# A change to a kernel

A Trainium2 kernel in raw Bass. Each change is traced through the code before it is run; then its result is given, and at the end why.

## The inputs

From the reference program:

~~~python
kernel_name = 'mk_seq_preln_d1_jaxref_r4_f90dc3'
~~~

The reference program's inputs, by name, type and shape:

~~~text
L0_attn_x: float32 [4, 1024, 256]
L0_attn_time_maa_k: float32 [1, 1, 256]
L0_attn_time_maa_v: float32 [1, 1, 256]
L0_attn_time_maa_r: float32 [1, 1, 256]
L0_attn_time_maa_g: float32 [1, 1, 256]
L0_attn_time_decay: float32 [16, 1]
L0_attn_time_faaaa: float32 [16, 1]
L0_attn_Wr: float32 [256, 256]
L0_attn_Wk: float32 [256, 256]
L0_attn_Wv: float32 [256, 256]
L0_attn_Wg: float32 [256, 256]
L0_attn_Wo: float32 [256, 256]
L0_attn_ln_w: float32 [256]
L0_attn_ln_b: float32 [256]
L0_ffn_gate_w: float32 [8, 256]
L0_ffn_w1: float32 [8, 256, 896]
L0_ffn_w2: float32 [8, 896, 256]
L0_ffn_w3: float32 [8, 256, 896]
~~~

## The kernel

This version passes the check below. Parts that the changes do not touch are left out, as marked.

~~~python
from contextlib import ExitStack
import numpy as np
import concourse.bass as bass
from concourse import mybir
F32 = mybir.dt.float32
F32R = mybir.dt.float32r
I32 = mybir.dt.int32
U32 = mybir.dt.uint32
ALU = mybir.AluOpType
ACT = mybir.ActivationFunctionType
AX_X = mybir.AxisListType.X
P = 128
B, T, C = 4, 1024, 256
NTOK = B * T
H = 16
N = C // H
KT = C // P
Q = P
TPS = 2
W = TPS * Q
STEPS = NTOK // W
SPB = T // W
HG = 4
NG = H // HG
GPS = TPS * NG
# ... lines 26 to 28 left out
E = 8
F = 896
FT = F // P
CAP = T * 2 // E * 5 // 4
SLOTS = B * CAP
# ... lines 34 to 39 stand in the diff
    alone = {}
    def __init__(self, const, reg=None, least=0):
        self.const, self.reg, self.least = const, reg, least
    def __sub__(self, k):
        return At(self.const - k, self.reg, self.least)
    def __add__(self, k):
        return At(self.const + k, self.reg, self.least)
    def count(self, per=1, more=0):
        v = per * self.const + more
        return v if self.reg is None else self.reg * per + v
    def wait(self, eng, sem, per=1, more=0):
        v = self.count(per, more)
        if self.reg is None:
            if v > 0:
                eng.wait_ge(sem, v)
        else:
            assert per * (self.least + self.const) + more > 0
            eng.wait_ge(sem, v)
            if eng in At.alone:
                eng.sem_inc(At.alone[eng], 1)
    def valid(self, n):
        return self.reg is not None or 0 <= self.const < n
class Chain:
    def __init__(self, eng, sem):
        self.eng, self.sem, self.n = eng, sem, 0
    def add(self, ins):
        self.n += 1
        ins.then_inc(self.sem, 1)
    def sync(self):
        self.eng.wait_ge(self.sem, self.n)
    def link(self, ins):
        self.add(ins)
        self.sync()
# ... lines 73 to 77 left out
def build(nc, x, maa, decay_row, decay_ch, u_row, wrT, wkT, wvT, wgT, woT, lnw, lnb, gateT, w1, w2, w3, out):
    disp = nc.dram_tensor("disp", [E * SLOTS, ROW], F32).ap()
    persist = ExitStack()
    with persist:
        def tensors(ctx):
            def sb(name, shape, dt=F32):
                return ctx.enter_context(nc.sbuf_tensor(name, shape, dt))
            def ps(name, shape):
                return ctx.enter_context(nc.psum_tensor(name, shape, F32))
            return sb, ps
        sems = {}
        def sem(name):
            if name not in sems:
                sems[name] = persist.enter_context(nc.semaphore(name))
            return sems[name]
        At.alone = {nc.sync: sem("sp_waited"), nc.gpsimd: sem("pool_waited")}
        sb, _ = tensors(persist)
        NW = KT * F
        whi = [[sb(f"whi0_{m}", [P, NW], F32R) for m in range(3)]]
        wlo = [[sb(f"wlo0_{m}", [P, NW], F32R) for m in range(3)]]
        wraw = [sb(f"wraw{k}", [P, NW]) for k in range(2)]
# ... lines 99 to 111 stand in the diff
    gate_sb = sb("gate_sb", [P, KT, E])
    maa_sb = sb("maa_sb", [P, 4, KT])
# ... lines 114 to 124 left out
    tri = sb("tri", [P, P])
    ones = sb("ones", [P, P])
# ... lines 127 to 134 left out
    iota_e = sb("iota_e", [P, E])
    base_i = sb("base_i", [P, E], I32)
    base = sb("base", [P, E])
    tok = sb("tok", [P, NTOK // P], I32)
# ... lines 139 to 168 left out
    row = [sb(f"row{k}", [P, TPS, ROW]) for k in range(2)]
# ... lines 170 to 172 left out
    lexp = sb("lexp", [P, TPS, E])
    lsum = sb("lsum", [P, TPS])
    lrec = sb("lrec", [P, TPS])
    top = sb("top", [P, TPS, 8])
    topi = sb("topi", [P, TPS, 8], U32)
    topf = sb("topf", [P, TPS, 2])
    hot = [[sb(f"hot{k}_{r}", [P, TPS, E]) for k in range(2)] for r in range(2)]
    took = [sb(f"took{r}", [P, TPS, E]) for r in range(2)]
    before = [sb(f"before{r}", [P, TPS, E]) for r in range(2)]
    over = sb("over", [P, TPS, E])
# ... lines 183 to 189 stand in the diff
    pK = ps("pK", [P, 512])
    pA = ps("pA", [P, KT, W])
    pB = ps("pB", [P, KT, W])
    pS = [ps(f"pS{k}", [P, HG, Q]) for k in range(2)]
# ... lines 194 to 198 left out
    p_count = pS[0][:, 0, 0:TPS * E].rearrange("p (t e) -> p t e", t=TPS)
# ... lines 200 to 203 left out
    set_dve, set_pool, set_act = sem("set_dve"), sem("set_pool"), sem("set_act")
    empty_out = sem("empty_out")
# ... lines 206 to 213 left out
    att_done, attm_ready, intra_done = sem("att_done"), sem("attm_ready"), sem("intra_done")
    ysq_ready, ssum_done, gstd_ready, yn_ready = sem("ysq_ready"), sem("ssum_done"), sem("gstd_ready"), sem("yn_ready")
    z_ready, zg_ready, wo_done = sem("z_ready"), sem("zg_ready"), sem("wo_done")
    x1_ready, x1_out, stat2_ready, rstd2_ready = sem("x1_ready"), sem("x1_out"), sem("stat2_ready"), sem("rstd2_ready")
    xn2_ready, x2t_done, x2T_ready = sem("xn2_ready"), sem("x2t_done"), sem("x2T_ready")
# ... lines 219 to 224 stand in the diff
    def walk(eng, step, before={}):
        for s in range(-1, SPB):
            if s in before:
                before[s]()
            step(At(s))
        with eng.Fori(SPB, STEPS - SPB + 1, SPB) as s0:
# ... lines 231 to 236 stand in the diff
        def _(sp):
            sp.dma_start(x_sb[:, 0:TPS, :], x_view[0][:, 0:TPS, :]).then_inc(x_in, 16)
            sp.dma_start(maa_sb[:], maa).then_inc(const_in, 16)
            for k in range(5):
                sp.dma_start(w_sb[k][:], weights[k].rearrange("(k p) c -> p k c", p=P)).then_inc(const_in, 16)
            for dst, src in ((gate_sb, gateT.rearrange("(k p) e -> p k e", p=P)), (lnw_sb, lnw), (lnb_sb, lnb), (u_sb, u_row)):
                sp.dma_start(dst[:], src).then_inc(const_in, 16)
            sp.wait_ge(x_in, 16)
            sp.dma_start(x_sb[:, TPS:T // P, :], x_view[0][:, TPS:, :]).then_inc(x_in, 16)
            for b in range(1, B):
                sp.wait_ge(x_in, 16 * (b + 1))
                sp.dma_start(x_sb[:, b * T // P:(b + 1) * T // P, :], x_view[b]).then_inc(x_in, 16)
            def clear_table():
                sp.wait_ge(set_pool, 3)
                for e in range(E):
                    sp.dma_start(disp[e * SLOTS:(e + 1) * SLOTS, :].rearrange("(p t) c -> p (t c)", p=P),
                                 empty[:, :, :].rearrange("p t c -> p (t c)")).then_inc(empty_out, 16)
            def step(s):
                front, post = s, s - 2
                if post.valid(STEPS):
                    post.wait(sp, x1_ready, 1, 1)
                    post.wait(sp, x1_out, 16)
                    q = post.count()
                    dst = out_view[q] if post.reg is None else out_view[bass.ds(q, 1)].rearrange("o p t c -> p (o t) c")
                    sp.dma_start(dst, x1[post.const % 2][:]).then_inc(x1_out, 16)
                if front.valid(STEPS):
                    front.wait(sp, rT_ready, 1, 1)
                    front.wait(sp, att_done, GPS)
                    if front.const == 0 and front.reg is None:
# ... lines 266 to 272 stand in the diff
            chain = Chain(pool, pool_chain)
            chain.add(nc.gpsimd.memset(ones[:], 1.0))
            chain.add(nc.gpsimd.memset(mhalf[:], -0.5))
            chain.add(nc.gpsimd.iota(lag_i[:], pattern=[[1, Q]], base=-1, channel_multiplier=-1))
            chain.add(nc.gpsimd.iota(col_i[:], pattern=[[1, Q]], base=0, channel_multiplier=0))
            chain.link(nc.gpsimd.iota(rest_i[:], pattern=[[0, 1]], base=Q - 1, channel_multiplier=-1))
            nc.gpsimd.affine_select(out=ident[:], in_=ones[:], compare_op=ALU.is_equal, fill=0.0,
                                    base=0, pattern=[[1, P]], channel_multiplier=-1).then_inc(set_pool, 1)
            def tables():
# ... lines 282 to 287 left out
                chain.add(nc.gpsimd.affine_select(out=tri[:], in_=ones[:], compare_op=ALU.is_ge, fill=0.0,
                                                  base=0, pattern=[[1, P]], channel_multiplier=-1))
                chain.sync()
                bd = blockdiag[:].rearrange("p (g n) -> p g n", n=N)
                chain.link(nc.gpsimd.affine_select(out=bd, in_=bd, compare_op=ALU.is_ge, fill=0.0,
                                                   base=0, pattern=[[-N, P // N], [0, N]], channel_multiplier=1))
                chain.link(nc.gpsimd.affine_select(out=bd, in_=bd, compare_op=ALU.is_ge, fill=0.0,
                                                   base=N - 1, pattern=[[N, P // N], [0, N]], channel_multiplier=-1))
                chain.reset()
                pool.wait_ge(set_act, 2)
                nc.gpsimd.affine_select(out=dmask[:], in_=dmask[:], compare_op=ALU.is_gt, fill=0.0,
                                        base=0, pattern=[[0, H], [1, Q]], channel_multiplier=-1).then_inc(set_pool, 1)
            def empty_rows():
                chain.link(nc.gpsimd.memset(empty[:], 0.0))
                chain.add(nc.gpsimd.tensor_copy(empty[:, :, ROW - 1].bitcast(I32), empty_i[:]))
# ... lines 303 to 314 stand in the diff
                    chain.link(nc.gpsimd.tensor_scalar(var1[:], mv1[:, :, 1], LN_EPS, None, ALU.add))
                    nc.gpsimd.tensor_tensor(rstd1[:], var1[:], mhalf[:, 0:TPS], ALU.pow).then_inc(rstd1_ready, 1)
                if front.valid(STEPS):
# ... lines 318 to 320 left out
                    pool.wait_ge(set_pool, 1)
# ... lines 322 to 325 left out
                if post.valid(STEPS):
                    post.wait(pool, stat2_ready, 1, 1)
                    pool.wait_ge(set_pool, 1)
                    chain.link(nc.gpsimd.tensor_scalar(var2[:], mv2[:, :, 1], LN_EPS, None, ALU.add))
                    nc.gpsimd.tensor_tensor(rstd2[:], var2[:], mhalf[:, 0:TPS], ALU.pow).then_inc(rstd2_ready, 1)
                if front.valid(STEPS):
                    front.wait(pool, intra_done, GPS)
                    front.wait(pool, rT_ready, 1, 1)
# ... lines 334 to 350 stand in the diff
        @block.scalar
        def _(act):
            for dst, src in ((lam_row, decay_row), (lam_ch, decay_ch)):
                nc.scalar.dma_start(dst[:], src).then_inc(decay_in, 16)
            act.wait_ge(decay_in, 32)
# ... lines 356 to 363 left out
            nc.scalar.activation(sdecay[:], lam_ch[:], ACT.Exp, scale=float(Q)).then_inc(set_act, 1)
            def step(s):
                front, att, post, send = s, s - 1, s - 2, s - 3
                if front.valid(STEPS):
# ... lines 368 to 370 left out
                    nc.scalar.copy(xT[front.const % 2][:, :, 1:], pX[:]).then_inc(xT_ready, 1)
                if send.valid(STEPS):
                    send.wait(act, lsub_ready, 1, 1)
                    nc.scalar.activation(lexp[:], lsub[:], ACT.Exp).then_inc(lexp_ready, 1)
# ... lines 375 to 388 left out
                if front.valid(STEPS):
                    front.wait(act, proj_done[1], 1, 1)
                    front.wait(act, att_done, GPS)
                    nc.scalar.copy(kT[:], pB[:]).then_inc(kT_ready, 1)
                if post.valid(STEPS):
                    post.wait(act, x2t_done, 1, 1)
                    post.wait(act, logit_done)
                    nc.scalar.copy(x2T[:], pO_ch).then_inc(x2T_ready, 1)
                if front.valid(STEPS):
                    front.wait(act, proj_done[2], 1, 1)
                    front.wait(act, intra_done, GPS)
# ... lines 400 to 404 left out
                if att.valid(STEPS):
                    att.wait(act, yn_ready, 1, 1)
                    att.wait(act, zg_ready)
                    for k in range(KT):
# ... lines 409 to 415 stand in the diff
            dve.wait_ge(set_pool, 1)
            chain.link(nc.vector.tensor_copy(lag[:], lag_i[:]))
# ... lines 418 to 424 left out
            nc.vector.tensor_scalar(lam_row[:], lam_row[:], 1.0e30, -1.0, ALU.min, ALU.mult).then_inc(set_dve, 1)
# ... lines 426 to 429 left out
            def center_v():
# ... lines 431 to 435 left out
                nc.vector.tensor_tensor(wv4, wv4, vmean[:].unsqueeze(2).to_broadcast([P, KT * H, N]), ALU.subtract).then_inc(set_dve, 1)
                chain.reset()
            def bonus():
# ... lines 439 to 441 left out
                for h in range(H):
                    ins = nc.vector.scalar_tensor_tensor(dmask[:, h, :], ident[:], u_sb[:, h:h + 1], dmask[:, h, :],
# ... lines 444 to 451 left out
            def mixing(s, k):
                s.wait(dve, proj_done[k])
                for c in range(KT):
                    ins = nc.vector.scalar_tensor_tensor(mix[k][:, c, :], diff[:, c, :], maa_sb[:, k, c:c + 1],
                                                         xT[s.const % 2][:, c, 1:], ALU.mult, ALU.add)
                ins.then_inc(mix_ready[k], 1)
            def step(s):
                nxt, front, att, post, send = s + 1, s, s - 1, s - 2, s - 3
                par_f, par_p, par_s = front.const % 2, post.const % 2, send.const % 2
                def mask_scores(g):
                    att.wait(dve, att_done, GPS, g + 1)
                    att.wait(dve, intra_done, GPS, g - 3)
                    q = g % NG
                    nc.vector.tensor_tensor(attm[g % 4][:], pS[g % 2][:], dmask[:, q * HG:(q + 1) * HG, :],
                                            ALU.mult).then_inc(attm_ready, 1)
                def next_state(c):
# ... lines 468 to 474 left out
                    chain.link(nc.vector.tensor_tensor(kvm[:], p_kv[:, c], blockdiag[:].unsqueeze(1).to_broadcast([P, KT, P]), ALU.mult))
                    for k in range(KT):
# ... lines 477 to 488 stand in the diff
                        dve.wait_ge(x_in, 16 * (nxt_b + 2 if nxt.const else 1))
                        xa = x_sb[:, nxt.const * TPS:(nxt.const + 1) * TPS, :]
# ... lines 491 to 529 left out
                if o:
                    post.wait(dve, wo_done, 1, 1)
                    post.wait(dve, x1_out, 16, -16)
                    xs = post.count(TPS)
                    src = x_sb[:, xs:xs + TPS, :] if post.reg is None else x_sb[:, bass.ds(xs, TPS), :]
                    nc.vector.tensor_tensor(x1[par_p][:], src, pO_tok, ALU.add).then_inc(x1_ready, 1)
                    post.wait(dve, x1_ready, 1, 1)
# ... lines 537 to 540 left out
                if a:
                    for g in range(NG, GPS):
                        mask_scores(g)
                if f:
                    mixing(front, 1)
                if o:
                    post.wait(dve, rstd2_ready, 1, 1)
                    post.wait(dve, stat2_ready, 1, 1)
                    post.wait(dve, sent, 16 * 2 * TPS, -16 * 2 * TPS)
                    post.wait(dve, x2t_done, 1, -1)
                    for t in range(TPS):
                        ins = nc.vector.tensor_scalar(row[par_p][:, t, 0:C], x1[par_p][:, t, :], mv2[:, t, 0:1],
                                                      rstd2[:, t:t + 1], ALU.subtract, ALU.mult)
# ... lines 554 to 589 stand in the diff
                    nc.vector.tensor_tensor(yn[:], pY[:], yn[:], ALU.mult).then_inc(yn_ready, 1)
                if f:
                    front.wait(dve, kt_done, 1, 1)
                    front.wait(dve, kv_done)
                    nc.vector.tensor_tensor(k_dec[:].rearrange("p t (h n) -> p t h n", n=N),
# ... lines 595 to 615 stand in the diff
        def _(pe):
            pe.wait_ge(set_pool, 1)
# ... lines 618 to 626 left out
            def group_norm(att, front):
# ... lines 628 to 631 left out
                for k in range(KT):
                    ins = nc.tensor.matmul(pX[:, k, :], blockdiag[:], ysq[:, k, :], start=True, stop=True)
# ... lines 634 to 641 stand in the diff
                    front.wait(pe, xT_ready)
                    for t in range(TPS):
                        for c in range(KT):
                            ins = nc.tensor.transpose(pX[:, c, t * Q:(t + 1) * Q], xn[:, t, c * P:(c + 1) * P], ident[:])
# ... lines 646 to 712 left out
                if post.valid(STEPS):
                    post.wait(pe, xn2_ready, 1, 1)
                    for t in range(TPS):
# ... lines 716 to 730 stand in the diff
                    for t in range(TPS):
                        for c in range(KT):
# ... lines 733 to 742 left out
                if post.valid(STEPS):
                    post.wait(pe, x2T_ready, 1, 1)
                    if att.valid(STEPS):
                        att.wait(pe, attm_ready, GPS, GPS)
# ... lines 747 to 752 left out
def phase_b(nc, sb, ps, ctx, sem, ident, whi, wlo, wraw, w1, w2, w3, disp, out):
    CW = max(n for _, n in CHUNKS) * P
    xtok = sb("xtok", [P, ST, ROW])
# ... lines 756 to 764 left out
    ysb = [sb(f"ysb{k}", [P, C]) for k in range(NY)]
    p1 = [ps(f"p1_{k}", [P, CW]) for k in range(2)]
# ... lines 767 to 773 stand in the diff
    weight_ready, index_ready = sem("weight_ready"), sem("index_ready")
    h_done, gated_ready, hid_ready = sem("h_done"), sem("gated_ready"), sem("hid_ready")
    hh_ready, hl_ready = sem("hh_ready"), sem("hl_ready")
    ffn_done, ysb_ready = sem("ffn_done"), sem("ysb_ready")
    added = [sem(f"added{k}") for k in range(NY)]
# ... lines 779 to 786 stand in the diff
    def pair(e):
        u = e.const % 2
        return e - u, u
    def walk(step):
        return step
# ... lines 792 to 799 left out
    def banks():
        for c, (t0, n) in enumerate(CHUNKS):
            if n * P * KT <= 512:
                yield c, range(KT), range(t0, t0 + n)
# ... lines 804 to 809 stand in the diff
    def bank_of(i, n):
        _, ks, ts = BANKS[i]
        w = len(ts) * P
        src = pt[n % 2][:, 0:len(ks) * w].rearrange("p (k s) -> p k s", k=len(ks))
        cut = (slice(None), slice(ks[0], ks[-1] + 1), slice(ts[0] * P, ts[0] * P + w))
        return src, cut
    def added_before(eng, e, more):
        even, u = pair(e)
        for r in range(NY):
            n = len(range(r, ST * u + more, NY))
            even.wait(eng, added[r], 16 * ST // NY, 16 * n)
    with nc.Block() as block:
        @block.sync
        def _(sp):
# ... lines 824 to 863 stand in the diff
                    if t == ST - 3 and (e + 1).valid(E):
                        keep_index(e + 1)
            run(pool, step)
# ... lines 867 to 880 stand in the diff
                e.wait(act, turned, TB, i + 1)
                nc.scalar.copy(xh[cut], src).then_inc(xh_ready, 1)
            def gate(e, c, f):
                k = (pair(e)[1] * HPE + c * FT + f) % 2
# ... lines 885 to 888 left out
            def hidden_hi(e, c, f):
# ... lines 890 to 895 left out
                nc.scalar.copy(hh[(u * NCH + c) % 2][:, f, 0:w], hid[k][:, 0:w]).then_inc(hh_ready, 1)
            def scale_out(e, t):
                j = ST * pair(e)[1] + t
                even, u = pair(e)
                e.wait(act, ffn_done, ST, t + 1)
                e.wait(act, weight_ready, 1, 1)
# ... lines 902 to 936 stand in the diff
                    for i in todo[:2]:
                        turn_hi(nxt, i)
# ... lines 939 to 942 left out
            def free_hidden(eng, e, c):
                n = c - 2 if c >= 2 else c - 2 + NCH
                past = e if c >= 2 else e - 1
                t0, cnt = CHUNKS[n]
                past.wait(eng, ffn_done, ST, t0 + cnt)
# ... lines 948 to 965 stand in the diff
                nc.vector.tensor_scalar(weight[e.const % 2][:], src, 1.0, None, ALU.mult).then_inc(weight_ready, 1)
                e.wait(dve, weight_ready, 1, 1)
                dve.sem_inc(rows_used, 1)
            def hidden_value(e, c, f):
# ... lines 970 to 973 left out
                nc.vector.tensor_tensor(hid[k][:, 0:w], gated[k][:, 0:w], p3[k][:, 0:w], ALU.mult).then_inc(hid_ready, 1)
            def hidden_lo(e, c, f):
# ... lines 976 to 980 left out
                nc.vector.tensor_tensor(hl[s][:, f, 0:w], hid[k][:, 0:w], hh[s][:, f, 0:w].bitcast(F32),
                                        ALU.subtract).then_inc(hl_ready, 1)
            def hidden(e, c):
                for f in range(FT):
                    hidden_value(e, c, f)
# ... lines 986 to 1004 stand in the diff
                    keep_weight(nxt)
            run(dve, step)
        @block.tensor
        def _(pe):
# ... lines 1009 to 1015 stand in the diff
                    for b, t in enumerate(ts):
                        ins = nc.tensor.transpose(src[:, a, b * P:(b + 1) * P], xtok[:, t, k * P:(k + 1) * P], ident[:])
                ins.then_inc(turned, 1)
            def up(e, c):
                u = pair(e)[1]
# ... lines 1021 to 1027 stand in the diff
                    e.wait(pe, hid_ready, HPE, c * FT + f - 1)
                    for m, dst in ((0, p1[k]), (1, p3[k])):
                        for kt in range(KT):
                            wcut = slice(kt * F + f * P, kt * F + (f + 1) * P)
# ... lines 1032 to 1036 left out
            def down(e, t):
                u = pair(e)[1]
                c = next(i for i, (t0, n) in enumerate(CHUNKS) if t0 <= t < t0 + n)
# ... lines 1040 to 1046 stand in the diff
                for f in range(FT):
                    a, b = hh[s][:, f, off:off + P], hl[s][:, f, off:off + P]
                    cut = slice(f * C, (f + 1) * C)
                    nc.tensor.matmul(py[j % 2][:, 0:C], a, hi[:, cut], start=(f == 0), stop=False)
# ... lines 1051 to 1059 left out
            def step(e):
                nxt = e + 1
# ... lines 1062 to 1082 left out
    att = "L0_attn_"
# ... lines 1084 to 1102 left out
~~~

## The check

Each version is built for the chip and then run in the instruction-level simulator with its race detector on. The run must end, and the outputs must be finite and agree with the reference within bounds. A version can fail by a data race, a semaphore race, a deadlock, NaN or inf, wrong values, a read of memory that it has not written, or a refusal by the build. The simulator fills memory that was never written with NaN and refuses most reads of bytes that still belong to an earlier tile. The race detector takes semaphore waits and drains, with what follows from them, as order. Queue order serves between TensorE's matmuls and transposes, except in the row-tile case below; on another engine it does not order a compute instruction's write after an earlier compute instruction's read, whatever the distance. It also counts as data races, when nothing orders them, two engines on one PSUM bank and 32-partition quadrant, reads included; two matmuls from different row tiles of one tiling mode into one bank and quadrant; and two Pool instructions in which different Q7 cores both read or both write the same 16 partitions, the cores being counted from each operand's start partition. A wait on an engine's compute instruction covers its earlier compute instructions. Most reads of SBUF or PSUM bytes last written under another tensor's name are refused, padding included.

## Change 1, to the kernel above

~~~diff
--- before.py
+++ after.py
@@ -34,6 +34,8 @@
 ST = SLOTS // P
 ROW = C + E + 1
 DROP = 1.0e6
+WP = 4
+WPC = KT * F // WP
 CHUNKS = [(0, 4), (4, 4), (8, 2)]
 NCH = len(CHUNKS)
 class At:
@@ -99,13 +101,17 @@
         ident = sb("ident", [P, P])
         with ExitStack() as ctx:
             phase_a(nc, *tensors(ctx), ctx, sem, ident, x, maa, decay_row, decay_ch, u_row,
-                    (wrT, wkT, wvT, wgT, woT), lnw, lnb, gateT, disp, out)
+                    (wrT, wkT, wvT, wgT, woT), lnw, lnb, gateT, disp, out, whi[0], wlo[0], wraw, (w1, w3))
         with ExitStack() as ctx:
             sb2, ps2 = tensors(ctx)
             whi.append([sb2(f"whi1_{m}", [P, NW], F32R) for m in range(3)])
             wlo.append([sb2(f"wlo1_{m}", [P, NW], F32R) for m in range(3)])
             phase_b(nc, sb2, ps2, ctx, sem, ident, whi, wlo, wraw, w1, w2, w3, disp, out)
-def phase_a(nc, sb, ps, ctx, sem, ident, x, maa, decay_row, decay_ch, u_row, weights, lnw, lnb, gateT, disp, out):
+def expert_views(w1, w3, w2):
+    return [w1.rearrange("e (k p) f -> e p k f", p=P), w3.rearrange("e (k p) f -> e p k f", p=P),
+            w2.rearrange("e (j p) c -> e p j c", p=P) if w2 is not None else None]
+def phase_a(nc, sb, ps, ctx, sem, ident, x, maa, decay_row, decay_ch, u_row, weights, lnw, lnb, gateT, disp, out,
+            whi, wlo, wraw, first_w):
     x_sb = sb("x_sb", [P, (STEPS + 1) * TPS, C])
     w_sb = [sb(f"w_sb{k}", [P, KT, C]) for k in range(5)]
     WR, WK, WV, WG, WO = w_sb
@@ -183,7 +189,7 @@
     slotf = sb("slotf", [P, TPS, E])
     pick = [sb(f"pick{k}", [P, TPS, E]) for k in range(2)]
     slot_k = sb("slot_k", [P, 2, TPS])
-    slot_i = sb("slot_i", [P, 2, TPS], I32)
+    slot_i = [sb(f"slot_i{k}", [P, 2, TPS], I32) for k in range(2)]
     mixt = sb("mixt", [P, KT, W])
     pX = ps("pX", [P, KT, W])
     pO = ps("pO", [P, 512])
@@ -219,6 +225,8 @@
     logit_done, lsub_ready, lexp_ready, took_ready = sem("logit_done"), sem("lsub_ready"), sem("lexp_ready"), sem("took_ready")
     count_done, slot_ready, sent = sem("count_done"), sem("slot_ready"), sem("sent")
     dve_chain, pool_chain = sem("dve_chain"), sem("pool_chain")
+    w_in = [sem(f"w_in{k}") for k in range(2)]
+    whi_ready, wlo_ready = sem("whi_ready"), sem("wlo_ready")
     NCONST = 5 + 5
     x_view = x.rearrange("(b t p) c -> b p t c", b=B, p=P)
     out_view = out[0:NTOK, :].rearrange("(s t p) c -> s p t c", t=TPS, p=P)
@@ -231,6 +239,8 @@
             for j in range(SPB):
                 step(At(j, s0, SPB))
         for s in range(STEPS, STEPS + 3):
+            if s in before:
+                before[s]()
             step(At(s))
     with nc.Block() as block:
         @block.sync
@@ -266,7 +276,11 @@
                         sp.wait_ge(set_dve, 1)
                     for h in range(HPB):
                         sp.dma_start(r_heads[h * N:(h + 1) * N, :, h, :], rT[h * N:(h + 1) * N, :, :]).then_inc(heads_ready, 16)
-            walk(sp, step, {1: clear_table})
+            def first_weights():
+                for m in range(2):
+                    sp.dma_start(wraw[m][:].rearrange("p (k f) -> p k f", k=KT),
+                                 expert_views(*first_w, None)[m][0]).then_inc(w_in[m], 16)
+            walk(sp, step, {1: clear_table, STEPS: first_weights})
             sp.wait_ge(x1_out, 16 * STEPS)
         @block.gpsimd
         def _(pool):
@@ -303,12 +317,25 @@
                 chain.link(nc.gpsimd.memset(x_sb[:, STEPS * TPS:, :], 0.0))
                 chain.reset()
                 nc.gpsimd.engine_nop().then_inc(set_pool, 1)
+            def scatter(send):
+                send.wait(pool, slot_ready, 1, 1)
+                if send.reg is None and send.const == 0:
+                    pool.wait_ge(empty_out, 16 * E)
+                pool.wait_ge(set_pool, 1)
+                for k in range(2):
+                    for t in range(TPS):
+                        nc.gpsimd.indirect_dma_start(
+                            disp, bass.IndirectOffsetOnAxis(ap=slot_i[send.const % 2][:, k, t:t + 1], axis=0),
+                            row[send.const % 2][:, t, :], None,
+                            bounds_check=E * SLOTS - 1, oob_is_err=False).then_inc(sent, 16)
             def step(s):
                 nxt, front, post, send = s + 1, s, s - 2, s - 3
                 if post.valid(STEPS):
                     post.wait(pool, wo_done)
                     post.wait(pool, z_ready, 1, 1)
                     nc.gpsimd.tensor_tensor(zg[:], z[:], gT[post.const % 2][:], ALU.mult).then_inc(zg_ready, 1)
+                if s.reg is None and s.const == STEPS + 1:
+                    scatter(send - 1)
                 if nxt.valid(STEPS):
                     nxt.wait(pool, stat1_ready, 1, 1)
                     pool.wait_ge(set_pool, 1)
@@ -334,17 +361,15 @@
                     nc.gpsimd.tensor_tensor(
                         r_dec[:].rearrange("p k (t i) -> p k t i", i=Q), rT[:].rearrange("p k (t i) -> p k t i", i=Q),
                         rdecay[:].unsqueeze(2).to_broadcast([P, KT, TPS, Q]), ALU.mult).then_inc(rdec_ready, 1)
-                if send.valid(STEPS):
-                    send.wait(pool, slot_ready, 1, 1)
-                    if send.reg is None and send.const == 0:
-                        pool.wait_ge(empty_out, 16 * E)
-                    pool.wait_ge(set_pool, 1)
-                    for k in range(2):
-                        for t in range(TPS):
-                            nc.gpsimd.indirect_dma_start(
-                                disp, bass.IndirectOffsetOnAxis(ap=slot_i[:, k, t:t + 1], axis=0),
-                                row[send.const % 2][:, t, :], None,
-                                bounds_check=E * SLOTS - 1, oob_is_err=False).then_inc(sent, 16)
+                if send.valid(STEPS) and s.const != STEPS:
+                    scatter(send)
+                if s.reg is None and s.const == STEPS:
+                    for m in range(2):
+                        for q in range(WP):
+                            cut = slice(q * WPC, (q + 1) * WPC)
+                            pool.wait_ge(whi_ready, WP * m + q + 1)
+                            nc.gpsimd.tensor_tensor(wlo[m][:, cut], wraw[m][:, cut], whi[m][:, cut].bitcast(F32),
+                                                    ALU.subtract).then_inc(wlo_ready, 1)
                 chain.reset()
             walk(pool, step, {0: tables, 1: empty_rows})
             pool.wait_ge(sent, 16 * 2 * TPS * STEPS)
@@ -409,7 +434,13 @@
                         ins = nc.scalar.activation(z[:, k, :], yn[:, k, :], ACT.Identity,
                                                    scale=lnw_sb[:, k:k + 1], bias=lnb_sb[:, k:k + 1])
                     ins.then_inc(z_ready, 1)
-            walk(act, step)
+            def first_high():
+                for m in range(2):
+                    act.wait_ge(w_in[m], 16)
+                    for q in range(WP):
+                        cut = slice(q * WPC, (q + 1) * WPC)
+                        nc.scalar.copy(whi[m][:, cut], wraw[m][:, cut]).then_inc(whi_ready, 1)
+            walk(act, step, {STEPS: first_high})
         @block.vector
         def _(dve):
             chain = Chain(dve, dve_chain)
@@ -477,12 +508,61 @@
                         ins = nc.vector.scalar_tensor_tensor(new[:, k, :], old[:, k, :], sdecay[:, k:k + 1], kvm[:, k, :],
                                                              ALU.mult, ALU.add)
                     ins.then_inc(state_ready, 1)
+                def route():
+                    send.wait(dve, lexp_ready, 1, 1)
+                    prob = row[par_s][:, :, C:C + E]
+                    chain.link(nc.vector.reduce_sum(lsum[:], lexp[:], axis=AX_X))
+                    chain.link(nc.vector.reciprocal(lrec[:], lsum[:]))
+                    ts = send.count(TPS)
+                    src = tok[:, ts:ts + TPS] if send.reg is None else tok[:, bass.ds(ts, TPS)]
+                    chain.add(nc.vector.tensor_copy(row[par_s][:, :, ROW - 1].bitcast(I32), src))
+                    chain.link(nc.vector.tensor_tensor(prob, lexp[:], lrec[:].unsqueeze(2).to_broadcast([P, TPS, E]), ALU.mult))
+                    for t in range(TPS):
+                        chain.add(nc.vector.max(top[:, t, :], prob[:, t, :]))
+                    chain.sync()
+                    for t in range(TPS):
+                        chain.add(nc.vector.max_index(topi[:, t, :], top[:, t, :], prob[:, t, :]))
+                    chain.sync()
+                    chain.link(nc.vector.tensor_copy(topf[:], topi[:, :, 0:2]))
+                    for k in range(2):
+                        chain.add(nc.vector.tensor_tensor(hot[par_s][k][:], iota_e[:].unsqueeze(1).to_broadcast([P, TPS, E]),
+                                                          topf[:, :, k:k + 1].to_broadcast([P, TPS, E]), ALU.is_equal))
+                    chain.sync()
+                    send.wait(dve, count_done)
+                    chain.link(nc.vector.tensor_tensor(took[par_s][:], hot[par_s][0][:], hot[par_s][1][:], ALU.add))
+                    nc.vector.tensor_tensor(before[par_s][:, 1, :], before[par_s][:, 0, :], took[par_s][:, 0, :],
+                                            ALU.add).then_inc(took_ready, 1)
+                    following = before[1 - par_s][:, 0, :]
+                    if send.const % SPB == SPB - 1:
+                        chain.add(nc.vector.memset(following, 0.0))
+                    else:
+                        send.wait(dve, took_ready, 1, 1)
+                        chain.add(nc.vector.tensor_tensor(following, before[par_s][:, 1, :], took[par_s][:, 1, :], ALU.add))
+                def slots():
+                    send.wait(dve, count_done, 1, 1)
+                    if send.const % SPB == 0 and not (send.reg is None and send.const == 0):
+                        chain.link(nc.vector.tensor_scalar(base[:], base[:], float(CAP), None, ALU.add))
+                    chain.add(nc.vector.tensor_scalar(over[:], p_count, float(CAP), DROP, ALU.is_gt, ALU.mult))
+                    chain.link(nc.vector.tensor_tensor(slotf[:], p_count, base[:].unsqueeze(1).to_broadcast([P, TPS, E]), ALU.add))
+                    chain.link(nc.vector.tensor_tensor(slotf[:], slotf[:], over[:], ALU.add))
+                    for k in range(2):
+                        chain.add(nc.vector.tensor_tensor(pick[k][:], slotf[:], hot[par_s][k][:], ALU.mult))
+                    chain.sync()
+                    for k in range(2):
+                        chain.add(nc.vector.reduce_sum(slot_k[:, k, :], pick[k][:], axis=AX_X))
+                    chain.sync()
+                    if send.reg is None:
+                        send.wait(dve, sent, 16 * 2 * TPS, -16 * 2 * TPS)
+                    nc.vector.tensor_copy(slot_i[par_s][:], slot_k[:]).then_inc(slot_ready, 1)
                 a, f, o, r = att.valid(STEPS), front.valid(STEPS), post.valid(STEPS), send.valid(STEPS)
                 if r:
                     send.wait(dve, logit_done, 1, 1)
                     chain.link(nc.vector.reduce_max(lmax[:], p_logit, axis=AX_X))
                     nc.vector.tensor_tensor(lsub[:], p_logit, lmax[:].unsqueeze(2).to_broadcast([P, TPS, E]),
                                             ALU.subtract).then_inc(lsub_ready, 1)
+                    if not (a or f):
+                        route()
+                        slots()
                 if nxt.valid(STEPS):
                     if nxt.reg is None:
                         nxt_b = nxt.const // SPB
@@ -554,36 +634,8 @@
                     ins.then_inc(xn2_ready, 1)
                 if f:
                     mixing(front, 2)
-                if r:
-                    send.wait(dve, lexp_ready, 1, 1)
-                    prob = row[par_s][:, :, C:C + E]
-                    chain.link(nc.vector.reduce_sum(lsum[:], lexp[:], axis=AX_X))
-                    chain.link(nc.vector.reciprocal(lrec[:], lsum[:]))
-                    ts = send.count(TPS)
-                    src = tok[:, ts:ts + TPS] if send.reg is None else tok[:, bass.ds(ts, TPS)]
-                    chain.add(nc.vector.tensor_copy(row[par_s][:, :, ROW - 1].bitcast(I32), src))
-                    chain.link(nc.vector.tensor_tensor(prob, lexp[:], lrec[:].unsqueeze(2).to_broadcast([P, TPS, E]), ALU.mult))
-                    for t in range(TPS):
-                        chain.add(nc.vector.max(top[:, t, :], prob[:, t, :]))
-                    chain.sync()
-                    for t in range(TPS):
-                        chain.add(nc.vector.max_index(topi[:, t, :], top[:, t, :], prob[:, t, :]))
-                    chain.sync()
-                    chain.link(nc.vector.tensor_copy(topf[:], topi[:, :, 0:2]))
-                    for k in range(2):
-                        chain.add(nc.vector.tensor_tensor(hot[par_s][k][:], iota_e[:].unsqueeze(1).to_broadcast([P, TPS, E]),
-                                                          topf[:, :, k:k + 1].to_broadcast([P, TPS, E]), ALU.is_equal))
-                    chain.sync()
-                    send.wait(dve, count_done)
-                    chain.link(nc.vector.tensor_tensor(took[par_s][:], hot[par_s][0][:], hot[par_s][1][:], ALU.add))
-                    nc.vector.tensor_tensor(before[par_s][:, 1, :], before[par_s][:, 0, :], took[par_s][:, 0, :],
-                                            ALU.add).then_inc(took_ready, 1)
-                    following = before[1 - par_s][:, 0, :]
-                    if send.const % SPB == SPB - 1:
-                        chain.add(nc.vector.memset(following, 0.0))
-                    else:
-                        send.wait(dve, took_ready, 1, 1)
-                        chain.add(nc.vector.tensor_tensor(following, before[par_s][:, 1, :], took[par_s][:, 1, :], ALU.add))
+                if r and (a or f):
+                    route()
                 if a:
                     att.wait(dve, gstd_ready, 1, 1)
                     chain.link(nc.vector.reciprocal(yn[:], yn[:]))
@@ -595,21 +647,8 @@
                                             pK_tok.rearrange("p t (h n) -> p t h n", n=N),
                                             kdecay[:].unsqueeze(1).unsqueeze(3).to_broadcast([P, TPS, H, N]),
                                             ALU.mult).then_inc(kdec_ready, 1)
-                if r:
-                    send.wait(dve, count_done, 1, 1)
-                    if send.const % SPB == 0 and not (send.reg is None and send.const == 0):
-                        chain.link(nc.vector.tensor_scalar(base[:], base[:], float(CAP), None, ALU.add))
-                    chain.add(nc.vector.tensor_scalar(over[:], p_count, float(CAP), DROP, ALU.is_gt, ALU.mult))
-                    chain.link(nc.vector.tensor_tensor(slotf[:], p_count, base[:].unsqueeze(1).to_broadcast([P, TPS, E]), ALU.add))
-                    chain.link(nc.vector.tensor_tensor(slotf[:], slotf[:], over[:], ALU.add))
-                    for k in range(2):
-                        chain.add(nc.vector.tensor_tensor(pick[k][:], slotf[:], hot[par_s][k][:], ALU.mult))
-                    chain.sync()
-                    for k in range(2):
-                        chain.add(nc.vector.reduce_sum(slot_k[:, k, :], pick[k][:], axis=AX_X))
-                    chain.sync()
-                    send.wait(dve, sent, 16 * 2 * TPS)
-                    nc.vector.tensor_copy(slot_i[:], slot_k[:]).then_inc(slot_ready, 1)
+                if r and (a or f):
+                    slots()
                 chain.reset()
             walk(dve, step, {0: center_v, 1: bonus, 2: lambda: dve.wait_ge(set_pool, 3)})
         @block.tensor
@@ -634,8 +673,20 @@
                 ins.then_inc(ssum_done, 1)
             def step(s):
                 front, att, post, send = s, s - 1, s - 2, s - 3
+                def count(send):
+                    if send.valid(STEPS):
+                        send.wait(pe, took_ready, 1, 1)
+                        if att.valid(STEPS):
+                            att.wait(pe, attm_ready, GPS, GPS)
+                        send.wait(pe, slot_ready)
+                        r = send.const % 2
+                        cnt = pS[0][:, 0, 0:TPS * E]
+                        nc.tensor.matmul(cnt, tri[:], took[r][:].rearrange("p t e -> p (t e)"), start=True, stop=False)
+                        nc.tensor.matmul(cnt, ones[:], before[r][:].rearrange("p t e -> p (t e)"), start=False, stop=True).then_inc(count_done, 1)
                 if s.reg is None and s.const == 1:
                     pe.wait_ge(set_pool, 2)
+                if not att.valid(STEPS):
+                    count(send)
                 if front.valid(STEPS):
                     front.wait(pe, xn_ready, 1, 1)
                     front.wait(pe, gstd_ready, 1, -1)
@@ -716,15 +767,8 @@
                         for c in range(KT):
                             ins = nc.tensor.transpose(pO_ch[:, c, t * Q:(t + 1) * Q], row[post.const % 2][:, t, c * P:(c + 1) * P], ident[:])
                     ins.then_inc(x2t_done, 1)
-                if send.valid(STEPS):
-                    send.wait(pe, took_ready, 1, 1)
-                    if att.valid(STEPS):
-                        att.wait(pe, attm_ready, GPS, GPS)
-                    send.wait(pe, slot_ready)
-                    r = send.const % 2
-                    cnt = pS[0][:, 0, 0:TPS * E]
-                    nc.tensor.matmul(cnt, tri[:], took[r][:].rearrange("p t e -> p (t e)"), start=True, stop=False)
-                    nc.tensor.matmul(cnt, ones[:], before[r][:].rearrange("p t e -> p (t e)"), start=False, stop=True).then_inc(count_done, 1)
+                if att.valid(STEPS):
+                    count(send)
                 if front.valid(STEPS):
                     front.wait(pe, mix_ready[2], 1, 1)
                     front.wait(pe, rT_ready, 1, 1)
@@ -767,7 +811,7 @@
     p3 = [ps(f"p3_{k}", [P, CW]) for k in range(2)]
     py = [ps(f"py{k}", [P, 512]) for k in range(2)]
     pt = [ps(f"pt{k}", [P, 512]) for k in range(2)]
-    rows_in, rows_used = sem("rows_in"), sem("rows_used")
+    rows_in, rows_used = [sem(f"rows_in{k}") for k in range(2)], sem("rows_used")
     w_in = [sem(f"w_in{k}") for k in range(2)]
     whi_ready, wlo_ready = sem("whi_ready"), sem("wlo_ready")
     turned, xh_ready, xl_ready = sem("turned"), sem("xh_ready"), sem("xl_ready")
@@ -779,8 +823,7 @@
     HPE = NCH * FT
     TB = 2 * NCH - 1
     rows_view = disp.rearrange("(e p t) c -> e p (t c)", e=E, p=P)
-    w_view = [w1.rearrange("e (k p) f -> e p k f", p=P), w3.rearrange("e (k p) f -> e p k f", p=P),
-              w2.rearrange("e (j p) c -> e p j c", p=P)]
+    w_view = expert_views(w1, w3, w2)
     def row_of(view, e):
         i = e.count()
         return view[i] if e.reg is None else view[bass.ds(i, 1)].squeeze(0)
@@ -804,6 +847,7 @@
             else:
                 for k in range(KT):
                     yield c, range(k, k + 1), range(t0, t0 + n)
+    ROW_LOADS = [(0, CHUNKS[0][1]), (CHUNKS[0][1], ST)]
     BANKS = list(banks())
     assert len(BANKS) == TB
     LAST_BANK = [max(i for i, b in enumerate(BANKS) if b[0] == c) for c in range(NCH)]
@@ -824,40 +868,55 @@
             def load_rows(e):
                 e.wait(sp, turned, TB)
                 e.wait(sp, rows_used, 2)
-                sp.dma_start(xtok[:].rearrange("p t c -> p (t c)"), row_of(rows_view, e)).then_inc(rows_in, 16)
+                for k, (a, b) in enumerate(ROW_LOADS):
+                    sp.dma_start(xtok[:, a:b, :].rearrange("p t c -> p (t c)"),
+                                 row_of(rows_view, e)[:, a * ROW:b * ROW]).then_inc(rows_in[k], 16)
             def load_weights(e, m):
                 even, u = pair(e)
                 k = (3 * u + m) % 2
-                e.wait(sp, whi_ready, 3, m - 1)
-                e.wait(sp, wlo_ready, 3, m - 1)
+                e.wait(sp, wlo_ready, 3 * WP, WP * (m - 1))
                 dst = wraw[k][:].rearrange("p (k f) -> p k f", k=KT if m < 2 else FT)
                 sp.dma_start(dst, row_of(w_view[m], e)).then_inc(w_in[k], 16)
             load_rows(At(0))
-            for m in range(3):
-                load_weights(At(0), m)
+            load_weights(At(0), 2)
             def step(e):
                 nxt = e + 1
                 if nxt.valid(E):
+                    for m in range(2):
+                        load_weights(nxt, m)
                     load_rows(nxt)
-                    for m in range(3):
-                        load_weights(nxt, m)
+                    load_weights(nxt, 2)
             run(sp, step)
         @block.gpsimd
         def _(pool):
             def keep_index(e):
-                e.wait(pool, rows_in, 16, 16)
-                pool.wait_ge(rows_in, 16)
+                for k in range(2):
+                    e.wait(pool, rows_in[k], 16, 16)
+                pool.wait_ge(rows_in[0], 16)
                 nc.gpsimd.tensor_copy(index[e.const % 2][:], xtok[:, :, ROW - 1].bitcast(I32)).then_inc(index_ready, 1)
                 e.wait(pool, index_ready, 1, 1)
                 pool.sem_inc(rows_used, 1)
+            def split_lo(e, m):
+                u = pair(e)[1]
+                k = (3 * u + m) % 2
+                for q in range(WP):
+                    cut = slice(q * WPC, (q + 1) * WPC)
+                    e.wait(pool, whi_ready, 3 * WP, WP * m + q + 1)
+                    pool.wait_ge(rows_in[0], 16)
+                    nc.gpsimd.tensor_tensor(wlo[e.const % 2][m][:, cut], wraw[k][:, cut], whi[e.const % 2][m][:, cut].bitcast(F32),
+                                            ALU.subtract).then_inc(wlo_ready, 1)
             keep_index(At(0))
+            split_lo(At(0), 2)
             def step(e):
+                if (e + 1).valid(E):
+                    for m in range(3):
+                        split_lo(e + 1, m)
                 added_before(pool, e, 0)
                 even, u = pair(e)
                 for t in range(ST):
                     j = ST * u + t
                     e.wait(pool, ysb_ready, ST, t + 1)
-                    pool.wait_ge(rows_in, 16)
+                    pool.wait_ge(rows_in[0], 16)
                     nc.gpsimd.indirect_dma_start(
                         out, bass.IndirectOffsetOnAxis(ap=index[e.const % 2][:, t:t + 1], axis=0),
                         ysb[j % NY][:], None, compute_op=ALU.add).then_inc(added[j % NY], 16)
@@ -867,14 +926,15 @@
             added_before(pool, At(E), 0)
         @block.scalar
         def _(act):
-            def split_hi(e, m):
+            def split_hi(e, m, q):
                 even, u = pair(e)
+                cut = slice(q * WPC, (q + 1) * WPC)
                 even.wait(act, w_in[(3 * u + m) % 2], 24, 16 * ((3 * u + m) // 2 + 1))
                 if m < 2:
                     e.wait(act, h_done, HPE, -HPE)
                 else:
                     e.wait(act, ffn_done, ST, -ST)
-                nc.scalar.copy(whi[e.const % 2][m][:], wraw[(3 * u + m) % 2][:]).then_inc(whi_ready, 1)
+                nc.scalar.copy(whi[e.const % 2][m][:, cut], wraw[(3 * u + m) % 2][:, cut]).then_inc(whi_ready, 1)
             def turn_hi(e, i):
                 u = e.const % 2
                 src, cut = bank_of(i, TB * u + i)
@@ -902,35 +962,32 @@
                 if e.reg is not None or ST * e.const + t >= NY:
                     even.wait(act, added[j % NY], 16 * ST // NY, 16 * (j // NY))
                 nc.scalar.activation(ysb[j % NY][:], py[j % 2][:, 0:C], ACT.Copy, scale=weight[e.const % 2][:, t:t + 1]).then_inc(ysb_ready, 1)
-            def hidden(e, c):
+            def hidden(e, c, pieces):
                 for f in range(FT):
                     gate(e, c, f)
                     if f:
                         hidden_hi(e, c, f - 1)
+                        if pieces:
+                            split_hi(e + 1, *pieces.pop(0))
                 hidden_hi(e, c, FT - 1)
             def scale_chunk(e, c):
                 t0, n = CHUNKS[c]
                 for t in range(t0, t0 + n):
                     scale_out(e, t)
-            for m in range(2):
-                split_hi(At(0), m)
             for i in range(TB):
                 turn_hi(At(0), i)
-            split_hi(At(0), 2)
+            for q in range(WP):
+                split_hi(At(0), 2, q)
             def step(e):
                 nxt = e + 1
                 more = nxt.valid(E)
-                hidden(e, 0)
-                if more:
-                    split_hi(nxt, 0)
-                hidden(e, 1)
+                pieces = [(m, q) for m in range(3) for q in range(WP)] if more else []
+                hidden(e, 0, pieces)
+                hidden(e, 1, pieces)
+                assert not pieces
                 scale_chunk(e, 0)
-                if more:
-                    split_hi(nxt, 1)
-                hidden(e, 2)
+                hidden(e, 2, pieces)
                 scale_chunk(e, 1)
-                if more:
-                    split_hi(nxt, 2)
                 t0, n = CHUNKS[2]
                 todo = list(range(TB)) if more else []
                 for t in range(t0, t0 + n):
@@ -948,18 +1005,13 @@
             run(act, step)
         @block.vector
         def _(dve):
-            def split_lo(e, m):
-                u = pair(e)[1]
-                k = (3 * u + m) % 2
-                e.wait(dve, whi_ready, 3, m + 1)
-                nc.vector.tensor_tensor(wlo[e.const % 2][m][:], wraw[k][:], whi[e.const % 2][m][:].bitcast(F32),
-                                        ALU.subtract).then_inc(wlo_ready, 1)
             def turn_lo(e, i):
                 src, cut = bank_of(i, TB * (e.const % 2) + i)
                 e.wait(dve, xh_ready, TB, i + 1)
                 nc.vector.tensor_tensor(xl[cut], src, xh[cut].bitcast(F32), ALU.subtract).then_inc(xl_ready, 1)
             def keep_weight(e):
-                e.wait(dve, rows_in, 16, 16)
+                for k in range(2):
+                    e.wait(dve, rows_in[k], 16, 16)
                 e.wait(dve, ysb_ready, ST, -ST)
                 col = e.count(1, C)
                 src = xtok[:, :, col] if e.reg is None else xtok[:, :, bass.ds(col, 1)].squeeze(2)
@@ -986,19 +1038,14 @@
                     if f:
                         hidden_lo(e, c, f - 1)
                 hidden_lo(e, c, FT - 1)
-            for m in range(2):
-                split_lo(At(0), m)
             for i in range(TB):
                 turn_lo(At(0), i)
             keep_weight(At(0))
-            split_lo(At(0), 2)
             def step(e):
                 nxt = e + 1
                 more = nxt.valid(E)
                 for c in range(NCH):
                     hidden(e, c)
-                    if more:
-                        split_lo(nxt, c)
                 if more:
                     for i in range(TB):
                         turn_lo(nxt, i)
@@ -1009,7 +1056,7 @@
             def turn(e, i):
                 n = TB * (e.const % 2) + i
                 _, ks, ts = BANKS[i]
-                e.wait(pe, rows_in, 16, 16)
+                e.wait(pe, rows_in[0 if ts[-1] < ROW_LOADS[0][1] else 1], 16, 16)
                 e.wait(pe, xl_ready, TB, i - 1)
                 src, _ = bank_of(i, n)
                 for a, k in enumerate(ks):
@@ -1021,7 +1068,7 @@
                 t0, n = CHUNKS[c]
                 w = n * P
                 e.wait(pe, xl_ready, TB, LAST_BANK[c] + 1)
-                e.wait(pe, wlo_ready, 3, 2)
+                e.wait(pe, wlo_ready, 3 * WP, 2 * WP)
                 hi, lo = whi[e.const % 2], wlo[e.const % 2]
                 for f in range(FT):
                     k = (u * HPE + c * FT + f) % 2
@@ -1040,7 +1087,7 @@
                 s = (u * NCH + c) % 2
                 j = ST * u + t
                 e.wait(pe, hl_ready, HPE, FT * (c + 1))
-                e.wait(pe, wlo_ready, 3, 3)
+                e.wait(pe, wlo_ready, 3 * WP, 3 * WP)
                 e.wait(pe, ysb_ready, ST, t - 1)
                 off = (t - CHUNKS[c][0]) * P
                 hi, lo = whi[e.const % 2][2], wlo[e.const % 2][2]
~~~

### Trace

1. Hunks in order.
- WP=4 and WPC=2*896/4=448 are added.
- phase_a now receives `whi[0]`, `wlo[0]`, `wraw` and (w1, w3); `expert_views` is new.
- `slot_i` becomes two tiles.
- Phase A takes `w_in`, `whi_ready`, `wlo_ready`, and `walk` honours `before` at steps 16..18.
- sp gets `first_weights`, act gets `first_high`, and both run before step 16.
- Pool's scatter becomes a function. Scatter 13 moves from step 16 to step 17, and step 16 gains eight low-part subtractions.
- DVE's `route` and `slots` run early when neither a nor f holds; the `sent` wait in `slots` changes.
- PE's `count` runs early when att is invalid.
- Phase B: `rows_in` splits in two, weights go in quarters, and the low split moves from DVE to Pool.

2. Do the shared semaphore names keep their counts? `sem(name)` caches in `sems`, so phase B continues from w_in[0]=w_in[1]=16 and whi_ready=wlo_ready=8. `load_weights(At(0), 2)` uses k=0 and waits wlo_ready 4*(2-1)=4. Its DMA takes w_in[0] to 32, and `split_hi` waits 16*(2//2+1)=32. Agreed.

3. Quarter counts in phase B. Expert 1:
- m=0 goes into wraw[1] and waits 12-4=8, which is expert 0's m=1.
- m=1 goes into wraw[0] and waits 12, which is m=2 finished.
- m=2 goes into wraw[1] and waits 16, which is expert 1's m=0.

Dropping the `whi_ready` wait is covered, because Pool's subtraction waits for each whi quarter first. Expert 7 repeats this with 84 in place of 12.

4. Can phase B lock up? FT=7 gives six pops per `hidden`. Two calls take all 12 pieces, so `assert not pieces` holds. Pool does `split_lo(e+1, 0..2)` before its scatters. Act finishes the pieces before `scale_chunk(e, 0)`, so the `added` waits do not block them. The m=2 load sits behind `load_rows(e+1)`, which needs turned 5*(e+1) and rows_used 2*(e+1). Both concern expert e, whose turns and keeps fall in step e-1. No cycle in the printed lines.

5. Rows. Bank groups for chunk 0 are t 0..3 and use rows_in[0]; chunks 1 and 2 use t 4..9 and rows_in[1]. The two DMAs write disjoint columns 0:4*ROW and 4*ROW:10*ROW. `keep_index` and `keep_weight` wait on both. The separate semaphores suit two DMAs in flight together.

6. Operands. Pool subtracts SBUF from SBUF, with no PSUM involved, and all operands start at partition 0. wraw[m] is fully DMA-written (2*896=1792 elements) before act waits w_in[m]>=16, and whi quarters are written before Pool reads them. SBUF growth is one tiny slot_i, so no space question arises.

7. Early `count` on PE at step 17: att=16 is invalid and send=14. It writes pS[0], whose last DVE reads are mask_scores for att 15. PE waits took_ready>=15, and that DVE instruction comes after those reads in step 17. `send.wait(pe, slot_ready)` asks 14, reached in step 16. What else lies in that bank is partly in omitted lines.

8. Deadlock at the tail. Step 17:
- Act gives lexp for send 14 at once, DVE `route` gives took 15, PE counts, and DVE `slots` gives slot_ready 15.
- Pool does zg(15), then `scatter(send - 1)`=scatter(13), which needs slot_ready 14.
- DVE later computes x1 and stat2 for post 15, and Pool answers rstd2.

Everything advances.

9. Now `sent`, at 64 per scatter. In a middle step, s=8: send=5, post=6. DVE waits `post.wait(dve, sent, 64, -64)`=64*5=320, scatters 0..4. Scatter 5 needs slot_ready 6, which `slots()` raises after that wait. So no increment beyond 320 can exist while the wait is pending. The missing `sent` wait in `slots` for a register send is covered by this same line.

10. Step 16: post=14 waits 64*13=832, scatters 0..12. Scatter 13 needs slot_ready 14, raised later, so the wait is clean. `slots` for send 13 asks 768, already seen in step 15. slot_i[1] was last read by scatter 11, so it is free.

11. Step 17: send=14, post=15, a and f both false. DVE now runs `route(); slots()` first. `slots` waits sent>=832 (already seen) and raises slot_ready to 15. Only afterwards does DVE do x1(15) and stat2(15), wait rstd2_ready 16, and reach `post.wait(dve, sent, 16 * 2 * TPS, -16 * 2 * TPS)` = 64*14 = 896. That wait must mean scatter 13 has finished reading row[1], since the next instruction writes `row[par_p][:, t, 0:C]` with par_p=1.

12. What can Pool have issued by then? Its step 17 order is zg(15), scatter(13), var2(15), rstd2(15), then `scatter(send)` for 14. Scatter 14 waits `slot_ready`>=15, already true, and `set_pool`. It has no wait on `sent`. Pool therefore issues scatter 14 right after rstd2, the very event that releases DVE towards its 896 wait.

13. Values: 832 before. Scatter 13's four DMAs add 64 and scatter 14's four add 64, all unordered. With 48 of scatter 13's 64 landed and 16 of scatter 14's, sent is 832+48+16=896, and the wait passes while a scatter 13 DMA may still read row[1]. Does one queue order them? The Trainium skill's DMA page says completion is not FIFO, and that two DMAs in flight on one semaphore let the later fill the earlier's count. Before the change, slot_ready 15 rose at the end of step 17, after this wait, so scatter 14 could not be in flight.

14. Is there another order from scatter 13 to scatter 14 or to the row write? Pool's printed step has none. PE's count waits only took, attm and slot_ready. The omitted DVE lines 537 to 540 are before rstd2 and so before scatter 14; even a `sent` wait among them would have to be added to be relied on, and none is shown. The other multi-DMA semaphores are waited at totals, or sp waits before issuing again (`sp.wait_ge(x_in, 16 * (b + 1))`).

15. Step 18: send=15, `slots` waits sent>=896 again, with the same mixture possible. slot_i[1] was read by scatter 13, so that tile is exposed too.

16. Weighing: phase B and the prefetch trace clean. The fault lies in the drain, where the wait for 896 can be met by scatter 14's increments instead of scatter 13's. The data hazard on row[1] follows only from that ambiguous wait, so a semaphore race is the expected first report, with a data race second.

Verdict before the run: it fails with a semaphore race (chance of passing: 22 in 100).

### Result

The version failed with a semaphore race.

~~~text
SemaphoreRace: DVE (I-2248) waits for semaphore $156 sent >= 896, which can be met by Pool (I-643) (incremented it to 848), Pool (I-646) (incremented it to 864), Pool (I-649) (incremented it to 880), Pool (I-652) (incremented it to 896) and also by Pool (I-662) (incremented it to 912), Pool (I-665) (incremented it to 928), Pool (I-668) (incremented it to 944), Pool (I-671) (incremented it to 960): on hardware the wait may pass after either.
~~~

## Trying a fix

Step 13 found it: I-643 to I-652 are scatter 13's four DMAs (848 to 896), I-662 to I-671 scatter 14's (912 to 960). The repair can hold scatter 14 until `sent` reaches 896, in Pool's step 17, keeping the early `slots()`. It also covers step 15's repeated wait.

~~~diff
--- before.py
+++ after.py
@@ -362,4 +362,6 @@
                         r_dec[:].rearrange("p k (t i) -> p k t i", i=Q), rT[:].rearrange("p k (t i) -> p k t i", i=Q),
                         rdecay[:].unsqueeze(2).to_broadcast([P, KT, TPS, Q]), ALU.mult).then_inc(rdec_ready, 1)
+                if s.reg is None and s.const == STEPS + 1:
+                    send.wait(pool, sent, 16 * 2 * TPS)
                 if send.valid(STEPS) and s.const != STEPS:
                     scatter(send)
~~~

With send=14 Pool waits for 64*14=896 before scatter 14, so its increments come after all those that either DVE wait for 896 counts. Scatter 15 follows slot_ready 16, raised after the second wait. Pool has already issued scatter 13 and given rstd2, so no cycle appears. The counts stay unchanged. The remaining risk is a second fault hidden behind this one, in PE's early count or in phase B's quarters, where lines are left out. Chance of passing: 84 in 100.

The patched version passed the check.

The pass confirms that scatter 14 held until `sent` reaches 896 removes the reported race and leaves the counts and tail free of deadlock in the simulator; the patched version was not run on a chip. The patch cures the fault. It gives up only the overlap of scatters 13 and 14. Waiting for 896 in step 17's early `slots()`, before slot_ready rises, would be another place, at the price of holding DVE.

## Why change 1 failed

Settled rule: an increment that a wait did not count is safe if ordered after that wait, or after the increments that the wait counted. Scatter 14's were ordered after neither. The Trainium skill's page "DMA: Bandwidth & Descriptors" gives the chip's side: two DMAs in flight on one semaphore let the later fill the earlier's count. A chip could overwrite `row[1]` during the read (not run). Before the change, DVE's row wait preceded the increment of slot_ready, which kept scatter 14 back.

The trace in hindsight. The forecast before the first run was right, and steps 11 to 13 decided it. Step 14's sweep, "The other multi-DMA semaphores are waited at totals", went beyond the print, since the waits on `const_in` and `heads_ready` are left out. Among the printed semaphores, each `added` one is neither: `scale_out` waits on it at running counts, and Pool issues its DMAs. Steps 4 and 7 also touched left-out lines. Step 7 was wrong to call `mask_scores` for att 15 the last DVE reads of `pS[0]`: `p_count` is a view of it, and `slots()` for send 13 reads it later in step 16. PE's wait for slot_ready 14 covers those reads.

The second exposure in step 15, `slot_i[1]`, is gone in the patched version: Pool issues scatter 14 only after scatter 13's four DMAs are complete, so the step 18 wait for 896 means scatter 13 too. That version's pass also settles the check's view of the weight prefetch and the row split, which it keeps.

To carry over. When a change moves a ready signal ahead of a wait on a shared DMA semaphore, recheck in every step, the drain included, whether the next DMA batch can be issued before that wait passes. If it can, hold that batch until the earlier one is complete, or count the batches in flight on separate semaphores.
